# A change to a kernel

A Trainium2 kernel in raw Bass. Each change is traced through the code before it is run; then its result is given, and at the end why.

## The inputs

The reference program's inputs, by name, type and shape:

~~~text
L0_attn_x: float32 [2, 1024, 128]
L0_attn_W_kv_down: float32 [128, 128]
L0_attn_W_k_up: float32 [128, 128]
L0_attn_W_v_up: float32 [128, 128]
L0_attn_W_q: float32 [128, 128]
L0_attn_W_q_rope: float32 [128, 32]
L0_attn_W_k_rope: float32 [128, 32]
L0_attn_W_o: float32 [128, 128]
L0_ffn_gate_W: float32 [8, 128]
L0_ffn_w1_e: float32 [8, 128, 512]
L0_ffn_w3_e: float32 [8, 128, 512]
L0_ffn_w2_e: float32 [8, 512, 128]
L0_ffn_w1_s: float32 [8, 128, 64]
L0_ffn_w3_s: float32 [8, 128, 64]
L0_ffn_w2_s: float32 [8, 64, 128]
L1_attn_in_w: float32 [128, 512]
L1_attn_conv_w: float32 [256, 1, 4]
L1_attn_conv_b: float32 [256]
L1_attn_x_proj_w: float32 [256, 96]
L1_attn_dt_w: float32 [64, 256]
L1_attn_dt_b: float32 [256]
L1_attn_A_log: float32 [256, 16]
L1_attn_D: float32 [256]
L1_attn_out_w: float32 [256, 128]
L1_attn_norm_w: float32 [128]
L1_ffn_k0: bool [256, 512]
L1_ffn_k1: bool [512, 512]
L1_ffn_k2: bool [512, 128]
L1_ffn_s0: float32 []
L1_ffn_s1: float32 []
L1_ffn_s2: float32 []
~~~

## The kernel

This version passes the check below. Parts that the changes do not touch are left out, as marked.

~~~python
from contextlib import ExitStack, contextmanager
import concourse.bass as bass
from concourse import mybir
F32 = mybir.dt.float32
F32R = mybir.dt.float32r
BF16 = mybir.dt.bfloat16
U8 = mybir.dt.uint8
ALU = mybir.AluOpType
ACT = mybir.ActivationFunctionType
AX = mybir.AxisListType
P = 128
B, T, D = 2, 1024, 128
NT = T // P
NC = T // 512
NH, HD, DR = 16, 8, 32
GH = 4
NG = NH // GH
SCORE_SCALE = float(HD + DR) ** -0.5
E, F, NS = 8, 512, 8
NF = F // P
# ... lines 21 to 23 left out
ROPE_ROWS = 3 * DR
NOPE_ROW = ROPE_ROWS
MAX_ROW = NOPE_ROW + 3 * HD
UNITS = [(c, kt) for c in range(NC) for kt in range(4 * (c + 1))]
NU = len(UNITS)
# ... lines 29 to 31 left out
NST = 3
# ... lines 33 to 35 left out
def bits(ap):
    return ap.bitcast(F32)
@contextmanager
def stage(nc, of, *names):
    if of not in SEMAPHORES:
        SEMAPHORES[of] = {n: nc.alloc_semaphore(f"{of}_{n}") for n in names}
    sems = SEMAPHORES[of]
    with nc.Block() as block:
        yield block, sems
    for q in sems.values():
        nc.sync.sem_clear(q)
def passed(e, sem, value):
    if not isinstance(value, int) or value > 0:
        e.wait_ge(sem, value)
def tile(s, bank, k):
    return s.ps[:, bank + k // 4, P * (k % 4):P * (k % 4 + 1)]
# ... lines 52 to 56 left out
def allocate(nc, ctx):
# ... lines 58 to 61 left out
    s.ps = ctx.enter_context(nc.psum_tensor("banks", [P, 8, 512], F32))
    s.ident = sb("ident", [P, P])
# ... lines 64 to 67 left out
    s.xT = sb("xT", [P, T])
# ... lines 69 to 73 left out
    s.qk_dram = nc.dram_tensor("qk_scratch", [2, 2, P, T], F32, kind="Internal").ap()
    return s
def setup(nc, s, i):
# ... lines 77 to 91 left out
    s.cols = sb("cols", [P, 4, NHALF])
# ... lines 93 to 97 left out
    with ExitStack() as ctx:
# ... lines 99 to 108 left out
        attention_loads = [
            (s.ident[:, :], i["ident"]), (s.mask[:, :], i["mask"]), (w_rope[:, 0, :], i["L0_attn_W_q_rope"]),
# ... lines 111 to 116 left out
        plain_loads = [(w[:, :], i[f"L0_attn_{n}"]) for n, w in s.w.items()] + [
# ... lines 118 to 121 left out
            (s.cols[:, 0, :].rearrange("p (h o) -> p h o", o=1), col(i["L1_attn_conv_b"])),
            (s.cols[:, 1, :].rearrange("p (h o) -> p h o", o=1), col(i["L1_attn_dt_b"])),
            (s.cols[:, 2, :].rearrange("p (h o) -> p h o", o=1), col(i["L1_attn_D"])),
            (s.cols[:, 3, 0:1], i["L1_attn_norm_w"].rearrange("(p o) -> p o", o=1)),
        ]
        with stage(nc, "setup", "attention_loaded", "gate_loaded", "dense_loaded", "plain_loaded", "turned", "exped",
                   "diffed") as (block, q):
            @block.sync
            def _(sp):
                with nc.allow_non_contiguous_dma(reason="single columns"):
                    for loads, loaded in ((attention_loads, q["attention_loaded"]), (gate_loads, q["gate_loaded"]),
                                          (dense_loads, q["dense_loaded"]), (plain_loads, q["plain_loaded"])):
                        for dst, src in loads:
                            sp.dma_start(dst, src).then_inc(loaded, 16)
                sp.wait_ge(q["plain_loaded"], 16 * len(plain_loads))
            @block.tensor
            def _(pe):
                pe.wait_ge(q["attention_loaded"], 16 * len(attention_loads))
                pe.wait_ge(q["gate_loaded"], 16 * len(gate_loads))
                nc.tensor.transpose(s.ps[:, 0, 0:E], gate_w[:, :], s.ident[0:E, 0:E]).then_inc(q["turned"], 1)
# ... lines 142 to 146 left out
            def _(dve):
                nc.vector.memset(s.neghalf[:, :], -0.5)
                dve.wait_ge(q["attention_loaded"], 16 * len(attention_loads))
                nc.vector.tensor_copy(s.ident_b[:, :], s.ident[:, :])
                nc.vector.tensor_copy(s.mask_b[:, :], s.mask[:, :])
                h = DR // 2
                for n in range(3):
                    for w in range(2):
                        nc.vector.tensor_copy(s.w_rot[:, w, 0, n, :], w_rope[:, w, :])
                        nc.vector.tensor_scalar(s.w_rot[:, w, 1, n, 0:h], w_rope[:, w, h:DR], -1.0, None, ALU.mult)
# ... lines 157 to 159 left out
                dve.wait_ge(q["turned"], 1)
                nc.vector.tensor_copy(s.gate_wT[:, :], s.ps[:, 0, 0:E])
                dve.wait_ge(q["exped"], 1)
                nc.vector.tensor_scalar(s.a_neg[:, :, :], s.a_neg[:, :, :], -1.0, None, ALU.mult)
                dve.wait_ge(q["dense_loaded"], 16 * len(dense_loads))
                nc.vector.tensor_tensor(diff[:, :], k0[:, 0, :], k0[:, 1, :], ALU.subtract).then_inc(q["diffed"], 1)
                nc.vector.tensor_scalar(s.d1[:, :, :], k1[:, :, :], 2.0, -1.0, ALU.mult, ALU.add)
                nc.vector.tensor_scalar(s.d2[:, :, :], k2[:, :, :], 2.0, -1.0, ALU.mult, ALU.add)
                nc.vector.tensor_scalar(s.scales[:, 0:2], s.scales[:, 0:2], 2.0, None, ALU.mult)
                dve.wait_ge(q["diffed"], 1)
                nc.vector.tensor_scalar(s.d0[:, :], diff[:, :], 2.0, None, ALU.mult)
def layer_norm(nc, s, product, terms, source=None, out=None, turn=True):
    HT = NT // NC
    TURN_BANK = 6
    with stage(nc, "layer_norm", "source_ready", "product", "summed", "stats", "aggregated", "with_eps", "rstd_ready",
               "normed", "turned", "stored", "summed_y") as (block, q):
        def copies(act):
            if out is None and turn:
                for c in range(NC):
                    act.wait_ge(q["turned"], c + 1)
                    nc.scalar.copy(s.xT[:, 512 * c:512 * (c + 1)], s.ps[:, TURN_BANK + c, :])
        if source and source[0] == "scalar":
            @block.scalar
            def _(act):
                for c in range(NC):
# ... lines 185 to 191 left out
        def _(dve):
            if source and source[0] == "vector":
                for c in range(NC):
                    source[1](dve, q, c).then_inc(q["source_ready"], 1)
            for c in range(NC):
                tiles = range(HT * c, HT * (c + 1))
# ... lines 198 to 206 left out
                dve.wait_ge(q["aggregated"], HT * (c + 1))
                nc.vector.tensor_scalar(s.veps[:, HT * c:HT * (c + 1)], s.mv[:, HT * c:HT * (c + 1), 1], EPS, None, ALU.add)\
                    .then_inc(q["with_eps"], 1)
            for k in range(NT):
                if k % HT == 0:
                    dve.wait_ge(q["rstd_ready"], k // HT + 1)
                nc.vector.tensor_scalar(s.x[:, k, :], s.x[:, k, :], s.mv[:, k, 0:1], s.rstd[:, k:k + 1],
                                        ALU.subtract, ALU.mult).then_inc(q["normed"], 1)
        @block.gpsimd
        def _(pool):
            for c in range(NC):
                half = slice(HT * c, HT * (c + 1))
                pool.wait_ge(q["with_eps"], c + 1)
                passed(pool, q["rstd_ready"], c)
                nc.gpsimd.tensor_tensor(s.rstd[:, half], s.veps[:, half], s.neghalf[:, half], ALU.pow)\
                    .then_inc(q["rstd_ready"], 1)
        @block.tensor
        def _(pe):
            for c in range(NC):
                if source:
                    pe.wait_ge(q["source_ready"], c + 1)
                for k in range(HT * c, HT * (c + 1)):
                    mm = product(k)
                mm.then_inc(q["product"], 1)
            if out is None and turn:
                for k in range(NT):
                    pe.wait_ge(q["normed"], k + 1)
                    mm = nc.tensor.transpose(s.ps[:, TURN_BANK + k // HT, P * (k % HT):P * (k % HT + 1)], s.x[:, k, :],
                                             s.ident[:, :])
                    if k % HT == HT - 1:
                        mm.then_inc(q["turned"], 1)
        if out is not None:
            @block.sync
            def _(sp):
                for c in range(NC):
                    sp.wait_ge(q["normed"], HT * (c + 1))
                    sp.dma_start(out[512 * c:512 * (c + 1), :].rearrange("(k p) d -> p k d", p=P),
# ... lines 244 to 349 stand in the diff
    FIRST_RING = (5, 6, 7, 0, 1, 2, 3)
    LAG = 2
    NP = LAG + 2
    N = NG * NU
    LAST_MAX_UNIT = NU - 2
    slots = [(u, k) for u in range(LAST_MAX_UNIT) for k in range(3)]
    slot_cost = [unit_width(*UNITS[u])[1] * (2, 3, 4)[k] for u, k in slots]
    piece_cost = [60 + min(P * (i + 1), 512 * (h + 1)) - 512 * h for j, i, h in PIECES]
    share, m, spent = {}, 0, 0
    for n, slot in enumerate(slots):
        first = m
        while m < NPC and spent + piece_cost[m] / 2 <= sum(piece_cost) * sum(slot_cost[:n + 1]) / sum(slot_cost):
            spent += piece_cost[m]
            m += 1
        share[slot] = range(first, m)
    assert m == NPC
    def ring(n):
# ... lines 367 to 389 stand in the diff
                    sp.dma_start(bits(t.st[g % NST][0][MAX_ROW + r:MAX_ROW + r + 1, :, :])
                                 .rearrange("p h (i t) -> p (h i) t", t=P),
                                 bits(t.nmT[r][:, :])).then_inc(q["rows_loaded"], 16)
            def store(g, c):
                sp.wait_ge(q["evacuated"], NC * g + c + 1)
                for j in range(GH):
                    h = GH * g + j
                    sp.dma_start(t.den[NT * h + 4 * c:NT * h + 4 * (c + 1), :],
                                 t.pv[c][32 * j + HD:32 * j + HD + 1, :].rearrange("p (i t) -> p i t", t=P))\
# ... lines 399 to 413 stand in the diff
        @block.tensor
        def _(pe):
            def max_piece(g, m):
# ... lines 417 to 423 stand in the diff
                    pe.wait_ge(q["max_used"], before + 1)
                if g and m == 0:
                    pe.wait_ge(q["lo_copied"], g)
                k0 = 512 * h
                w = min(P * (i + 1), 512 * (h + 1)) - k0
                diagonal = i // 4 == h
                st = t.st[g % NST]
                mm = nc.tensor.matmul(ps[:, bank, 0:w], st[0][0:MAX_ROW, j, P * i:P * (i + 1)],
                                      st[1][0:MAX_ROW, j, k0:k0 + w], start=True, stop=not diagonal)
                if diagonal:
                    mm = nc.tensor.matmul(ps[:, bank, w - P:w], s.ident_b[:, :], s.mask_b[:, :], start=False, stop=True)
                mm.then_inc(q["max_ready"], 1)
            def max_turn(g):
                pe.wait_ge(q["combined"], g + 1)
                nc.tensor.transpose(ps[0:GH * NT, MAX_BANK, 0:P], t.nm[:, 0, :, :].rearrange("p h i -> p (h i)"),
                                    s.ident[:, :]).then_inc(q["max_turned"], 1)
            def scores(n, pair):
                g, u = n // NU, n % NU
                c, kt = UNITS[u]
                q0, w = unit_width(c, kt)
                st = t.st[g % NST]
                if u == 0 and pair == 0:
                    pe.wait_ge(q["rows_loaded"], 32 * (g + 1))
                if n:
                    pe.wait_ge(q["exp_done"], 2 * n - 1 + pair)
                for j in (2 * pair, 2 * pair + 1):
                    mm = nc.tensor.matmul(ps[:, j, 0:w], st[1][0:MAX_ROW + 2, j, P * kt:P * (kt + 1)],
                                          st[0][0:MAX_ROW + 2, j, q0:q0 + w], start=True, stop=True)
                mm.then_inc(q["scores_ready"], 1)
            def values(n):
                g, u = n // NU, n % NU
                c, kt = UNITS[u]
                q0, w = unit_width(c, kt)
                pe.wait_ge(q["exp_done"], 2 * (n + 1))
                if kt >= 4 * c:
                    pe.wait_ge(q["masked"], NT * g + kt + 1)
                if kt == 0:
                    pe.wait_ge(q["v_copied"], g + 1)
                    if n:
                        pe.wait_ge(q["evacuated"], NC * g + c)
                for j in range(GH):
                    mm = nc.tensor.matmul(ps[32 * j:32 * (j + 1), PV_BANK, q0 - 512 * c:q0 - 512 * c + w],
                                          t.vg[g % 2][:, kt, j, :], t.p[n % NP][:, j, 0:w],
                                          start=(kt == 0), stop=(kt == 4 * c + 3))
                mm.then_inc(q["pv_done"], 1)
# ... lines 469 to 471 left out
            for n in range(N + LAG):
                g, u = n // NU, n % NU
# ... lines 474 to 484 left out
        def _(act):
            def evacuate(g, c):
                act.wait_ge(q["pv_done"], NU * g + (4 if c == 0 else NU))
                if g:
                    act.wait_ge(stored[c], 32 * GH * g)
                nc.scalar.copy(t.pv[c][:, :], ps[:, PV_BANK, :]).then_inc(q["evacuated"], 1)
            for n in (1, 2):
                for w in range(2):
                    nc.scalar.copy(t.st[n][w][0:ROPE_ROWS, :, :], over_heads(t.rot_st[w])).then_inc(q["filled"], 1)
            for n in range(N):
                g, u = n // NU, n % NU
# ... lines 496 to 498 left out
                for pair in range(2):
                    act.wait_ge(q["scores_ready"], 2 * n + pair + 1)
# ... lines 501 to 508 left out
        def _(pool):
            def copy_v(g):
                if g >= 2:
                    pool.wait_ge(q["pv_done"], NU * (g - 1))
                nc.gpsimd.tensor_copy(t.vg[g % 2][:, :, :, :], t.v16[:, :, GH * g:GH * (g + 1), :]).then_inc(q["v_copied"], 1)
            copy_v(0)
            for g in range(NG):
                for u, (c, kt) in enumerate(UNITS):
                    if kt < 4 * c:
                        continue
                    n = NU * g + u
                    pool.wait_ge(q["exp_done"], 2 * (n + 1))
                    d = t.p[n % NP][:, :, 0:P]
                    nc.gpsimd.affine_select(out=d, in_=d, compare_op=ALU.is_ge, fill=0.0, base=0,
                                            pattern=[[0, GH], [1, P]], channel_multiplier=-1).then_inc(q["masked"], 1)
# ... lines 524 to 526 left out
        def _(dve):
            for g in range(NG):
# ... lines 529 to 538 left out
                nc.vector.tensor_tensor(t.nm[:, 0, :, 4:NT], t.nm[:, 0, :, 4:NT], t.nm[:, 1, :, 4:NT], ALU.min)\
                    .then_inc(q["combined"], 1)
                dve.wait_ge(q["max_turned"], g + 1)
                if g:
                    dve.wait_ge(q["rows_loaded"], 32 * g)
                nc.vector.tensor_copy(t.nmT[0][:, :], ps[0:GH * NT, MAX_BANK, 0:P]).then_inc(q["hi_copied"], 1)
                dve.wait_ge(q["hi_copied"], g + 1)
                nc.vector.tensor_tensor(t.nmT[1][:, :], ps[0:GH * NT, MAX_BANK, 0:P], bits(t.nmT[0][:, :]), ALU.subtract)\
                    .then_inc(q["lo_copied"], 1)
def attention_output(nc, s, t, i):
    ps = s.ps
    with stage(nc, "attention_output", "weights_loaded", "whi_done", "inverted") as (block, q):
        @block.sync
        def _(sp):
            load_weights(sp, t, i, 0, q["weights_loaded"])
        @block.scalar
        def _(act):
            act.wait_ge(q["weights_loaded"], 48)
            for m in range(3):
                nc.scalar.copy(t.w[0][0][:, m, :], t.raw[0][:, m, :]).then_inc(q["whi_done"], 1)
        @block.gpsimd
        def _(pool):
            pool.wait_ge(q["whi_done"], 1)
            nc.gpsimd.tensor_tensor(t.w[0][1][:, 0, :], t.raw[0][:, 0, :], bits(t.w[0][0][:, 0, :]), ALU.subtract)
        @block.vector
        def _(dve):
            nc.vector.reciprocal(t.rden[:, :], t.den[:, :]).then_inc(q["inverted"], 1)
            dve.wait_ge(q["whi_done"], 3)
            for m in range(1, 3):
                nc.vector.tensor_tensor(t.w[0][1][:, m, :], t.raw[0][:, m, :], bits(t.w[0][0][:, m, :]), ALU.subtract)
        @block.tensor
        def _(pe):
            pe.wait_ge(q["inverted"], 1)
            for k in range(NT):
                nc.tensor.matmul(ps[:, 2 + k // 4, P * (k % 4):P * (k % 4 + 1)], s.head_rows[:, k, :], t.rden[:, :],
                                 start=True, stop=True)
    def divide(dve, q, c):
        return nc.vector.tensor_tensor(t.oT[:, 512 * c:512 * (c + 1)], t.uT[:, 512 * c:512 * (c + 1)], ps[:, 2 + c, :], ALU.mult)
    layer_norm(nc, s, lambda k: nc.tensor.matmul(tile(s, 0, k), t.oT[:, P * k:P * (k + 1)], s.w["W_o"][:, :],
                                                 start=True, stop=True),
               lambda k: nc.vector.tensor_tensor(s.x[:, k, :], s.x[:, k, :], tile(s, 0, k), ALU.add),
               source=("vector", divide))
def multi_head_attention(nc, s, t, x_row, rope):
    with ExitStack() as ctx:
        def sb(name, shape, dt=F32):
            return ctx.enter_context(nc.sbuf_tensor(name, shape, dt))
        t.rope_dram = rope
        t.st = [[sb(f"stack{n}{w}", [P, GH, T], F32R) for w in "qk"] for n in range(NST)]
        t.v16 = sb("v16", [P, NT, NH, 32])
        t.rot_st = [sb(f"rot_st_{w}", [ROPE_ROWS, T], F32R) for w in "qk"]
        with ExitStack() as early:
            def sbe(name, shape, dt=F32):
                return early.enter_context(nc.sbuf_tensor(name, shape, dt))
            t.ckvT = sbe("ckvT", [P, T])
            t.cos, t.sin = sbe("cos", [ROPE_ROWS, T]), sbe("sin", [ROPE_ROWS, T])
# ... lines 594 to 600 stand in the diff
                return early.enter_context(nc.sbuf_tensor(name, shape, dt))
            t.vg = [sbe(f"vg{n}", [P, NT, GH, 32]) for n in range(2)]
            t.p = [sbe(f"probs{n}", [P, GH, 512]) for n in range(4)]
            t.nm = sbe("minus_max", [P, 2, GH, NT])
            t.nmT = [sbe(f"minus_max_turned{n}", [GH * NT, P], F32R) for n in range(2)]
            t.pv = [sbe(f"pv{c}", [P, 512]) for c in range(NC)]
            attention(nc, s, t)
NE = E + 1
GATING_STEPS = 19
LOGIT_BANK = 6
UNITS_OF_STEP = NC * NF
def step_weights(i, k):
    def rows(w):
        return w.rearrange("(c p) d -> p c d", p=P)
    if k == 0:
        return (i["L0_ffn_w1_s"].rearrange("n d f -> d n f"), i["L0_ffn_w3_s"].rearrange("n d f -> d n f"),
                rows(i["L0_ffn_w2_s"].rearrange("n f d -> (n f) d")))
    return i["L0_ffn_w1_e"][k - 1], i["L0_ffn_w3_e"][k - 1], rows(i["L0_ffn_w2_e"][k - 1])
def load_weights(sp, t, i, k, loaded):
    for m, w in enumerate(step_weights(i, k)):
        dst = t.raw[k % 2][:, m, :]
        if m == 2:
            dst = dst.rearrange("p (c d) -> p c d", c=NF)
        elif k == 0:
            dst = dst.rearrange("p (n f) -> p n f", n=NS)
        sp.dma_start(dst, w).then_inc(loaded, 16)
def gating(nc, s, t, dve, q):
    def over_experts(ap):
        return ap.rearrange("p (i o) -> p i o", o=1).broadcast_to([P, NT, E])
    tt, red = nc.vector.tensor_tensor, nc.vector.tensor_reduce
    logits = s.ps[:, LOGIT_BANK, 0:E * NT].rearrange("p (i e) -> p i e", e=E)
    prob, pick, left = t.prob[:, :, :], t.pick[:, :, :], t.left[:, :, :]
    done = iter(range(1, GATING_STEPS))
    def last():
        dve.wait_ge(q["gating_step"], next(done))
    dve.wait_ge(q["logits"], 1)
    red(t.m[:, :], logits, AX.X, ALU.max).then_inc(q["gating_step"], 1)
    last()
    tt(prob, logits, over_experts(t.m[:, :]), ALU.subtract).then_inc(q["gating_step"], 1)
# ... lines 640 to 642 left out
    red(t.m[:, :], prob, AX.X, ALU.add).then_inc(q["gating_step"], 1)
# ... lines 644 to 648 left out
    tt(prob, prob, over_experts(t.m[:, :]), ALU.mult).then_inc(q["gating_step"], 1)
# ... lines 650 to 653 left out
    for k in range(2):
# ... lines 655 to 661 left out
        tt(pick, pick, s.rank[:, :, :], ALU.mult).then_inc(q["gating_step"], 1)
# ... lines 663 to 669 left out
        if k == 0:
            last()
            nc.vector.scalar_tensor_tensor(left, t.chosen[0][:, :, :], -2.0, left, ALU.mult, ALU.add)\
# ... lines 673 to 675 left out
    tt(pick, t.chosen[0][:, :, :], t.chosen[1][:, :, :], ALU.add).then_inc(q["gating_step"], 1)
    yield
    last()
    nc.vector.scalar_tensor_tensor(t.gates[:, :, :], pick, 0.5, prob, ALU.mult, ALU.mult).then_inc(q["gating_step"], 1)
    assert next(done, None) is None
def experts(nc, s, t, i):
    ps = s.ps
    A, U, ACC = 0, 2, 4
# ... lines 684 to 686 left out
    with stage(nc, "experts", "weights_loaded0", "weights_loaded1", "gate_loaded0", "gate_loaded1", "whi_done",
               "wlo_done", "gated", "xghi_done", "xglo_done", "hidden_ready", "silu_done", "h_done", "hhi_done",
               "hlo_done", "acc_done", "xhi_done", "xlo_done", "logits", "gating_step", "exped", "turned", "rows",
# ... lines 690 to 692 left out
        def chunk(c):
            return slice(512 * c, 512 * (c + 1))
# ... lines 695 to 706 left out
        def _(sp):
            for k in range(1, NE):
                p = k % 2
                if k >= 3:
                    sp.wait_ge(q["wlo_done"], 3 * (k - 2))
                load_weights(sp, t, i, k, weights_loaded[p])
                if k == 1:
                    sp.wait_ge(q["rows"], 1)
                    sp.dma_start(s.gate_dram[:, :], t.gateT[:, :]).then_inc(q["gates_stored"], 16)
                    sp.wait_ge(q["gates_stored"], 16)
                if k >= 3:
                    sp.wait_ge(q["gated"], NC * (k - 2))
                sp.dma_start(t.gate[p][:, :], s.gate_dram[k - 1].partition_broadcast(P)).then_inc(gate_loaded[p], 16)
        @block.tensor
        def _(pe):
            def hidden(k, p, u):
                n = k * NUNIT + u
                c, f = u // NF, u % NF
                if f == 0 and not is_step(k, 0):
                    pe.wait_ge(q["xglo_done"], (k - 1) * NC + c + 1)
                if is_step(n, 0):
                    pe.wait_ge(q["xlo_done"], 1)
                passed(pe, q["silu_done"], n - 1)
                passed(pe, q["h_done"], n - 1)
                gated = (t.xhi, t.xlo) if is_step(k, 0) else (t.xghi[p], t.xglo[p])
                for bank, m, x in ((A, 0, (t.xhi, t.xlo)), (U, 1, gated)):
                    if u == 0 and not is_step(k, 0):
                        pe.wait_ge(q["wlo_done"], (k - 1) * 3 + m + 1)
                    w = [t.w[p][part][:, m, P * f:P * (f + 1)] for part in range(2)]
                    for g, (wp, xp) in enumerate(((0, 0), (0, 1), (1, 0))):
                        mm = nc.tensor.matmul(ps[:, bank + u % 2, :], w[wp], x[xp][:, chunk(c)],
                                              start=g == 0, stop=g == 2)
                mm.then_inc(q["hidden_ready"], 1)
            def out(k, p, u, first, last):
# ... lines 741 to 745 left out
                w = [t.w[p][part][:, 2, P * f:P * (f + 1)] for part in range(2)]
                for g, (wp, hp) in enumerate(((0, 0), (0, 1), (1, 0))):
                    mm = nc.tensor.matmul(ps[:, ACC + c, :], w[wp], t.h[hp][u % 4][:, :],
                                          start=first and f == 0 and g == 0, stop=last and f == NF - 1 and g == 2)
                mm.then_inc(q["acc_done"], 1)
            def turn_gates():
                pe.wait_ge(q["gating_step"], GATING_STEPS)
                for n in range(NT):
                    mm = nc.tensor.transpose(ps[0:E, LOGIT_BANK + n // 4, P * (n % 4):P * (n % 4 + 1)], t.gates[:, n, :],
                                             s.ident[:, :])
                mm.then_inc(q["turned"], 1)
# ... lines 757 to 765 left out
            for n in range(NT):
                mm = nc.tensor.matmul(ps[:, LOGIT_BANK, E * n:E * (n + 1)], s.xT[:, P * n:P * (n + 1)], s.gate_wT[:, :],
                                      start=True, stop=True)
            mm.then_inc(q["logits"], 1)
# ... lines 770 to 773 left out
        def _(act):
            def prepare(k, p, before):
                for m in range(3):
# ... lines 777 to 782 left out
                    nc.scalar.copy(t.w[p][0][:, m, :], t.raw[p][:, m, :]).then_inc(q["whi_done"], 1)
                    yield
                for c in range(NC):
                    act.wait_ge(q["gated"], (k - 1) * NC + c + 1)
                    nc.scalar.copy(t.xghi[p][:, chunk(c)], t.xg[:, chunk(c)]).then_inc(q["xghi_done"], 1)
# ... lines 788 to 793 left out
            def high(k, u):
# ... lines 795 to 797 left out
                nc.scalar.copy(t.h[0][u % 4][:, :], t.hf[u % 2][:, :]).then_inc(q["hhi_done"], 1)
            def units(k, p, pieces):
                for u in range(NUNIT):
# ... lines 801 to 803 left out
                    if is_step(k, 0) and u == TURN_UNIT + 1:
                        act.wait_ge(q["turned"], 1)
                        nc.scalar.copy(t.gateT[:, :], ps[0:E, LOGIT_BANK:LOGIT_BANK + 2, :]).then_inc(q["rows"], 1)
# ... lines 807 to 811 left out
            nc.scalar.copy(t.xhi[:, :], s.xT[:, :]).then_inc(q["xhi_done"], 1)
# ... lines 813 to 825 left out
        def _(dve):
            def gate_input(k, p, before):
                for c in range(NC):
                    if c == 0:
                        dve.wait_ge(gate_loaded[p], before * 16 + 16)
                    if not is_step(k, 1):
                        dve.wait_ge(q["xglo_done"], (k - 1) * NC + c - 1)
# ... lines 833 to 835 left out
            def prepare(k, p, before):
# ... lines 837 to 847 left out
                for c in range(NC):
                    dve.wait_ge(q["xghi_done"], (k - 1) * NC + c + 1)
# ... lines 850 to 853 left out
            def units(k, p, pieces):
                for u in range(NUNIT):
# ... lines 856 to 858 left out
                    if is_step(k, 0):
                        nc.vector.scalar_tensor_tensor(t.hf[u % 2][:, :], t.g[u % 2][:, :], 0.5 / NS, ps[:, U + u % 2, :],
                                                       ALU.mult, ALU.mult).then_inc(q["h_done"], 1)
# ... lines 862 to 871 left out
            nc.vector.tensor_tensor(t.xlo[:, :], s.xT[:, :], bits(t.xhi[:, :]), ALU.subtract).then_inc(q["xlo_done"], 1)
            next(gate_steps)
            schedule(dve, prepare, units)
def expert_output(nc, s, t):
    def copy(act, q, c):
        return nc.scalar.copy(t.accT[:, 512 * c:512 * (c + 1)], s.ps[:, 4 + c, :])
# ... lines 878 to 911 left out
def mixer_inputs(nc, s, t):
    ps = s.ps
    TURN_BANK, U_BANK, X_BANK, DT_BANK = 0, 2, 2, 4
    def cols(c):
        return slice(512 * c, 512 * (c + 1))
# ... lines 917 to 923 left out
    HT = NT // NC
    with stage(nc, "mixer_inputs", "step", "rms", "normed", "turned", "hT_ready", "u_done", "conv_start", "conv", "padded",
# ... lines 926 to 928 left out
        def _(dve):
            tt = nc.vector.tensor_tensor
            tt(t.ss[:, :], s.rstd[:, :], s.rstd[:, :], ALU.mult).then_inc(q["step"], 1)
            dve.wait_ge(q["step"], 1)
            tt(t.ss[:, :], t.ss[:, :], s.mv[:, :, 1], ALU.mult).then_inc(q["step"], 1)
            dve.wait_ge(q["step"], 2)
            nc.vector.tensor_scalar(t.ss[:, :], t.ss[:, :], EPS, None, ALU.add).then_inc(q["step"], 1)
            nc.vector.memset(bits(t.bc[0:DTR, :]), 0.0)
            dve.wait_ge(q["rms"], 1)
            for c in range(NC):
                half = slice(HT * c, HT * (c + 1))
# ... lines 940 to 943 left out
            for c in range(NC):
                for k in range(3):
                    for h in range(NHALF):
# ... lines 947 to 949 left out
                        nc.vector.scalar_tensor_tensor(t.conv[h][:, cols(c)], t.upad[h][:, 512 * c + k:512 * (c + 1) + k],
                                                       s.conv_w[:, h, k:k + 1], t.conv[h][:, cols(c)],
                                                       ALU.mult, ALU.add).then_inc(q["conv"], 1)
            for c in range(NC):
                dve.wait_ge(q["x_dbl"], c + 1)
                nc.vector.tensor_copy(t.dt[:, cols(c)], ps[0:DTR, X_BANK + c, :]).then_inc(q["dt_ready"], 1)
                nc.vector.tensor_copy(t.bc[DTR:P, cols(c)], ps[DTR:P, X_BANK + c, :]).then_inc(q["bc_hi"], 1)
# ... lines 957 to 974 left out
        def _(pe):
            for c in range(NC):
                pe.wait_ge(q["normed"], c + 1)
                for k in range(HT * c, HT * (c + 1)):
                    mm = nc.tensor.transpose(tile(s, TURN_BANK, k), t.h[:, k, :], s.ident[:, :])
                mm.then_inc(q["turned"], 1)
# ... lines 981 to 987 left out
            for c in range(NC):
                pe.wait_ge(q["u_ready"], NHALF * (c + 1))
                for h in range(NHALF):
                    mm = nc.tensor.matmul(ps[:, X_BANK + c, :], s.x_proj[:, h, :], t.u[h][:, cols(c)], start=h == 0,
                                          stop=h == NHALF - 1)
                mm.then_inc(q["x_dbl"], 1)
# ... lines 994 to 999 left out
        def _(act):
            def silus(c):
                for h in range(NHALF):
                    act.wait_ge(q["res_done"], NHALF * c + h + 1)
                    nc.scalar.activation(t.sres[h][:, cols(c)], res_bank(c, h), ACT.Silu).then_inc(q["res_read"], 1)
                for h in range(NHALF):
                    act.wait_ge(q["conv"], 6 * c + 5 + h)
                    nc.scalar.activation(t.u[h][:, cols(c)], t.conv[h][:, cols(c)], ACT.Silu).then_inc(q["u_ready"], 1)
            for c in range(NC):
                act.wait_ge(q["turned"], c + 1)
                nc.scalar.activation(t.hT[:, cols(c)], ps[:, TURN_BANK + c, :], ACT.Copy, scale=s.cols[:, 3, 0:1])\
                    .then_inc(q["hT_ready"], 1)
            for n, (c, h) in enumerate(HALVES):
# ... lines 1013 to 1015 left out
                nc.scalar.copy(t.upad[h][:, 3 + 512 * c:3 + 512 * (c + 1)], u_bank(c, h)).then_inc(q["conv_start"], 1)
# ... lines 1017 to 1019 left out
            for n, (c, h) in enumerate(HALVES):
# ... lines 1021 to 1023 left out
                nc.scalar.activation(t.dpos[h][:, cols(c)], z, ACT.Relu, bias=b).then_inc(q["parts"], 1)
# ... lines 1025 to 1028 left out
def scan(nc, s, t):
    ps = s.ps
    Y, BB, CC = 0, 4, 6
    def flat(bank):
        return ps[:, bank:bank + 2, :].rearrange("p c t -> p (c t)")
    with stage(nc, "scan", "b_ready", "c_ready", "c_copied", "decay", "input", "state", "weighted",
               "summed") as (block, q):
        @block.tensor
        def _(pe):
            def spread(bank, n):
                for c in range(NC):
                    mm = nc.tensor.matmul(ps[:, bank + c, :], s.bc_rows[:, n:n + 1].broadcast_to([P, P]),
                                          t.bc[:, 512 * c:512 * (c + 1)], start=True, stop=True)
                return mm
            def gather(n):
                for h in range(NHALF):
                    pe.wait_ge(q["weighted"], NHALF * n + h + 1)
                    for c in range(NC):
                        mm = nc.tensor.matmul(ps[:, Y + 2 * h + c, :], s.ident[:, :], t.w[h][n % 2][:, 512 * c:512 * (c + 1)],
                                              start=n == 0, stop=n == DS - 1)
                    mm.then_inc(q["summed"], 1)
# ... lines 1050 to 1061 left out
        def _(act):
            for n in range(DS):
# ... lines 1064 to 1071 left out
                nc.scalar.copy(t.c[n % 2][:, :], flat(CC)).then_inc(q["c_copied"], 1)
        @block.vector
        def _(dve):
            for n in range(DS):
                for h in range(NHALF):
# ... lines 1077 to 1079 left out
                    nc.vector.tensor_tensor(t.inp[h][:, :], t.du[h][:, :], flat(BB), ALU.mult).then_inc(q["input"], 1)
                for h in range(NHALF):
# ... lines 1082 to 1086 left out
                    nc.vector.tensor_tensor_scan(t.state[h][n % 2][:, :], t.decay[h][n % 2][:, :], t.inp[h][:, :], 0.0,
                                                 ALU.mult, ALU.add).then_inc(q["state"], 1)
# ... lines 1089 to 1099 left out
def mixer_output(nc, s, t):
    def gate(dve, q, c):
        half = slice(512 * c, 512 * (c + 1))
        for h in range(NHALF):
            nc.vector.scalar_tensor_tensor(t.du[h][:, half], t.u[h][:, half], s.cols[:, 2, h:h + 1], s.ps[:, 2 * h + c, :],
                                           ALU.mult, ALU.add).then_inc(q["summed_y"], 1)
# ... lines 1106 to 1109 left out
    def product(k):
        for h in range(NHALF):
            mm = nc.tensor.matmul(tile(s, 4, k), t.delta[h][:, P * k:P * (k + 1)], s.out_w[:, h, :],
# ... lines 1113 to 1137 left out
def second_layer_dense(nc, s, out_row):
    ps = s.ps
    with ExitStack() as ctx:
# ... lines 1141 to 1145 left out
        with stage(nc, "second_layer_dense", "x_hi", "x_lo", "product", "relu_done", "hi_done", "lo_done",
                   "out") as (block, q):
            @block.tensor
            def _(pe):
                for n in range(2 * NF):
                    layer, f = n // NF, n % NF
                    bank = 2 * (n % 4)
# ... lines 1153 to 1158 left out
                    for c in range(NC):
                        for kc in range(1 if layer == 0 else NF):
                            w = (s.d0[:, P * f:P * (f + 1)] if layer == 0 else s.d1[:, kc, P * f:P * (f + 1)])
                            for part in range(2):
                                x = xp[part][:, 512 * c:512 * (c + 1)] if layer == 0 else hp[0][part][:, kc, 512 * c:512 * (c + 1)]
                                mm = nc.tensor.matmul(ps[:, bank + c, :], w, x, start=kc == 0 and part == 0,
                                                      stop=kc == (0 if layer == 0 else NF - 1) and part == 1)
                    mm.then_inc(q["product"], 1)
# ... lines 1167 to 1175 left out
            def _(dve):
                nc.vector.tensor_copy(xp[0][:, :], s.xT[:, :]).then_inc(q["x_hi"], 1)
                dve.wait_ge(q["x_hi"], 1)
                nc.vector.tensor_tensor(xp[1][:, :], s.xT[:, :], bits(xp[0][:, :]), ALU.subtract).then_inc(q["x_lo"], 1)
                for n in range(2 * NF):
                    dve.wait_ge(q["relu_done"], n + 1)
                    hi, lo = hp[n // NF][0][:, n % NF, :], hp[n // NF][1][:, n % NF, :]
                    nc.vector.tensor_copy(hi, hf[n % 2][:, :]).then_inc(q["hi_done"], 1)
                    dve.wait_ge(q["hi_done"], n + 1)
                    nc.vector.tensor_tensor(lo, hf[n % 2][:, :], bits(hi), ALU.subtract).then_inc(q["lo_done"], 1)
        def product(k):
            for kc in range(NF):
                for part in range(2):
                    mm = nc.tensor.matmul(tile(s, 0, k), hp[1][part][:, kc, P * k:P * (k + 1)], s.d2[:, kc, :],
# ... lines 1190 to 1208 left out
def dump(nc, s, o):
    with stage(nc, "dump", "d") as (block, q):
        @block.sync
        def _(sp):
            sp.dma_start(o.rearrange("(i p) d -> p i d", p=P), s.x[:, :, :]).then_inc(q["d"], 16)
            sp.wait_ge(q["d"], 16)
# ... lines 1215 to 1252 left out
~~~

## The check

Each version is built for the chip and then run in the instruction-level simulator with its race detector on. The run must end, and the outputs must be finite and agree with the reference within bounds. A version can fail by a data race, a semaphore race, a deadlock, NaN or inf, wrong values, a read of memory that it has not written, or a refusal by the build. The simulator fills memory that was never written with NaN and refuses most reads of bytes that still belong to an earlier tile. The race detector takes semaphore waits and drains, with what follows from them, as order. Queue order serves between TensorE's matmuls and transposes, except in the row-tile case below; on another engine it does not order a compute instruction's write after an earlier compute instruction's read, whatever the distance. It also counts as data races, when nothing orders them, two engines on one PSUM bank and 32-partition quadrant, reads included; two matmuls from different row tiles of one tiling mode into one bank and quadrant; and two Pool instructions in which different Q7 cores both read or both write the same 16 partitions, the cores being counted from each operand's start partition. A wait on an engine's compute instruction covers its earlier compute instructions. Most reads of SBUF or PSUM bytes last written under another tensor's name are refused, padding included.

## Change 1, to the kernel above

~~~diff
--- before.py
+++ after.py
@@ -244,106 +244,151 @@
                                  s.x[:, HT * c:HT * (c + 1), :]).then_inc(q["stored"], 16)
                 sp.wait_ge(q["stored"], 16 * NC)
 def projections(nc, s, t, x_row):
-    with stage(nc, "projections", "x_loaded", "rope_loaded", "turned", "xT_ready", "ckv_done", "q_done", "rot_done", "ckv_ready",
-               "hi_ready", "lo_ready", "k_done", "v_done", "v_ready", "products",
-               "rotated", "rot_hi", "rot_lo", "stacked", "filled", "stored") as (block, q):
-        ps = s.ps
+    ps = s.ps
+    HT = NT // NC
+    def cols(c):
+        return slice(512 * c, 512 * (c + 1))
+    def bank(first, c):
+        return ps[:, first + c, :]
+    TURN, LATENT, Q, ROT_Q, ROT_Q2, K, ROT_K, ROT_K2, V = 0, 2, 4, 6, 0, 2, 4, 6, 0
+    with stage(nc, "projections", "x_loaded", "rope_loaded", "turned", "xT_ready", "ckv_done", "q_done", "rot_done",
+               "ckv_ready", "hi_ready", "lo_ready", "k_done", "v_done", "products", "rotated",
+               "rot_hi", "rot_lo", "stacked", "filled", "stored", "stacks_loaded") as (block, q):
         @block.sync
         def _(sp):
-            sp.dma_start(s.x[:, :, :], x_row.rearrange("(i p) d -> p i d", p=P)).then_inc(q["x_loaded"], 16)
+            for c in range(NC):
+                sp.dma_start(s.x[:, HT * c:HT * (c + 1), :], x_row[cols(c), :].rearrange("(i p) d -> p i d", p=P))\
+                    .then_inc(q["x_loaded"], 16)
             sp.dma_start(t.cos[:, :], t.rope_dram[0]).then_inc(q["rope_loaded"], 16)
             sp.dma_start(t.sin[:, :], t.rope_dram[1]).then_inc(q["rope_loaded"], 16)
             for w in range(2):
-                sp.wait_ge(q["hi_ready"], w + 1)
-                sp.dma_start(s.qk_dram[w, 0], bits(t.nope[w][0][:, :])).then_inc(q["stored"], 16)
-                sp.wait_ge(q["lo_ready"], w + 1)
-                sp.dma_start(s.qk_dram[w, 1], bits(t.nope[w][1][:, :])).then_inc(q["stored"], 16)
+                sp.wait_ge(q["lo_ready"], NC * (w + 1))
+                for part in range(2):
+                    sp.dma_start(s.qk_dram[w, part], bits(t.nope[w][part][:, :])).then_inc(q["stored"], 16)
             sp.wait_ge(q["stored"], 64)
+            sp.wait_ge(q["filled"], NST)
+            for g in range(NST):
+                load_stack(sp, s, t, g, q["stacks_loaded"])
+            sp.wait_ge(q["stacks_loaded"], 96 * NST)
         @block.tensor
         def _(pe):
-            pe.wait_ge(q["x_loaded"], 16)
-            for i in range(NT):
-                mm = nc.tensor.transpose(ps[:, i // 4, P * (i % 4):P * (i % 4 + 1)], s.x[:, i, :], s.ident[:, :])
-            mm.then_inc(q["turned"], 1)
-            def project(bank, rows, lhsT, rhs):
-                for c in range(NC):
-                    mm = nc.tensor.matmul(ps[0:rows, bank + c, :], lhsT, rhs[:, 512 * c:512 * (c + 1)],
-                                          start=True, stop=True)
-                return mm
+            def project(out, lhsT, rhs, c):
+                return nc.tensor.matmul(out, lhsT, rhs[:, cols(c)], start=True, stop=True)
             def rot(w, a):
                 return s.w_rot[:, w, a, :, :].rearrange("p r d -> p (r d)")
-            pe.wait_ge(q["xT_ready"], 1)
-            project(2, P, s.w["W_kv_down"][:, :], s.xT).then_inc(q["ckv_done"], 1)
-            project(4, P, s.w["W_q"][:, :], s.xT).then_inc(q["q_done"], 1)
-            project(6, ROPE_ROWS, rot(0, 0), s.xT)
-            project(0, ROPE_ROWS, rot(0, 1), s.xT).then_inc(q["rot_done"], 1)
-            pe.wait_ge(q["ckv_ready"], 1)
-            project(2, P, s.w["W_k_up"][:, :], t.ckvT).then_inc(q["k_done"], 1)
-            pe.wait_ge(q["products"], 2)
-            project(6, ROPE_ROWS, rot(1, 0), t.ckvT)
-            project(0, ROPE_ROWS, rot(1, 1), t.ckvT).then_inc(q["rot_done"], 1)
-            pe.wait_ge(q["lo_ready"], 1)
-            for i in range(NT):
-                mm = nc.tensor.matmul(ps[:, 4 + i // 4, P * (i % 4):P * (i % 4 + 1)], t.ckvT[:, P * i:P * (i + 1)],
-                                      s.w["W_v_up"][:, :], start=True, stop=True)
-            mm.then_inc(q["v_done"], 1)
+            pe.wait_ge(q["x_loaded"], 16 * NC)
+            for c in range(NC):
+                for k in range(HT * c, HT * (c + 1)):
+                    mm = nc.tensor.transpose(tile(s, TURN, k), s.x[:, k, :], s.ident[:, :])
+                mm.then_inc(q["turned"], 1)
+            for c in range(NC):
+                pe.wait_ge(q["xT_ready"], c + 1)
+                project(bank(LATENT, c), s.w["W_kv_down"][:, :], s.xT, c).then_inc(q["ckv_done"], 1)
+            for c in range(NC):
+                project(bank(Q, c), s.w["W_q"][:, :], s.xT, c).then_inc(q["q_done"], 1)
+            for c in range(NC):
+                project(bank(ROT_Q, c)[0:ROPE_ROWS, :], rot(0, 0), s.xT, c)
+                project(bank(ROT_Q2, c)[0:ROPE_ROWS, :], rot(0, 1), s.xT, c).then_inc(q["rot_done"], 1)
+            for c in range(NC):
+                pe.wait_ge(q["ckv_ready"], c + 1)
+                project(bank(K, c), s.w["W_k_up"][:, :], t.ckvT, c).then_inc(q["k_done"], 1)
+            for c in range(NC):
+                pe.wait_ge(q["lo_ready"], c + 1)
+                project(bank(ROT_K, c)[0:ROPE_ROWS, :], rot(1, 0), t.ckvT, c)
+                pe.wait_ge(q["products"], 2 * (c + 1))
+                project(bank(ROT_K2, c)[0:ROPE_ROWS, :], rot(1, 1), t.ckvT, c).then_inc(q["rot_done"], 1)
+            for c in range(NC):
+                for k in range(HT * c, HT * (c + 1)):
+                    mm = nc.tensor.matmul(tile(s, V, k), t.ckvT[:, P * k:P * (k + 1)], s.w["W_v_up"][:, :],
+                                          start=True, stop=True)
+                mm.then_inc(q["v_done"], 1)
         @block.scalar
         def _(act):
-            act.wait_ge(q["turned"], 1)
-            nc.scalar.copy(s.xT[:, :], ps[:, 0:2, :]).then_inc(q["xT_ready"], 1)
-            act.wait_ge(q["ckv_done"], 1)
-            nc.scalar.copy(t.ckvT[:, :], ps[:, 2:4, :]).then_inc(q["ckv_ready"], 1)
-            act.wait_ge(q["q_done"], 1)
-            nc.scalar.copy(t.nope[0][0][:, :], ps[:, 4:6, :]).then_inc(q["hi_ready"], 1)
-            act.wait_ge(q["k_done"], 1)
-            nc.scalar.copy(t.nope[1][0][:, :], ps[:, 2:4, :]).then_inc(q["hi_ready"], 1)
-            for w in range(2):
-                act.wait_ge(q["rotated"], w + 1)
-                nc.scalar.copy(t.rot_st[w][:, :], t.rot[w][:, :]).then_inc(q["rot_hi"], 1)
-                if w == 0:
-                    act.wait_ge(q["v_done"], 1)
-                    nc.scalar.copy(t.v16[:, :, :, 0:HD],
-                                   ps[:, 4:6, :].rearrange("p c (i h d) -> p (c i) h d", i=4, d=HD))
-                act.wait_ge(q["rot_lo"], w + 1)
+            def rotary_rows(w, c):
+                act.wait_ge(q["rotated"], NC * w + c + 1)
+                nc.scalar.copy(t.rot_st[w][:, cols(c)], t.rot[w][:, cols(c)]).then_inc(q["rot_hi"], 1)
+            def low_rows(w, c):
+                act.wait_ge(q["rot_lo"], NC * w + c + 1)
                 lo = slice(2 * DR, 3 * DR) if w == 0 else slice(DR, 2 * DR)
-                nc.scalar.copy(t.rot_st[w][lo, :], t.rot_lo[lo, :]).then_inc(q["stacked"], 1)
-            act.wait_ge(q["stacked"], 1)
+                nc.scalar.copy(t.rot_st[w][lo, cols(c)], t.rot[w][lo, cols(c)]).then_inc(q["stacked"], 1)
+            for c in range(NC):
+                act.wait_ge(q["turned"], c + 1)
+                nc.scalar.copy(s.xT[:, cols(c)], bank(TURN, c)).then_inc(q["xT_ready"], 1)
+            for c in range(NC):
+                act.wait_ge(q["ckv_done"], c + 1)
+                nc.scalar.copy(t.ckvT[:, cols(c)], bank(LATENT, c)).then_inc(q["ckv_ready"], 1)
+            for c in range(NC):
+                act.wait_ge(q["q_done"], c + 1)
+                nc.scalar.copy(t.nope[0][0][:, cols(c)], bank(Q, c)).then_inc(q["hi_ready"], 1)
+            rotary_rows(0, 0)
+            for c in range(NC):
+                act.wait_ge(q["k_done"], c + 1)
+                nc.scalar.copy(t.nope[1][0][:, cols(c)], bank(K, c)).then_inc(q["hi_ready"], 1)
+            rotary_rows(0, 1)
+            low_rows(0, 0)
+            low_rows(0, 1)
+            rotary_rows(1, 0)
+            rotary_rows(1, 1)
+            low_rows(1, 0)
+            low_rows(1, 1)
+            for c in range(NC):
+                act.wait_ge(q["v_done"], c + 1)
+                nc.scalar.copy(t.v16[:, HT * c:HT * (c + 1), :, 0:HD],
+                               bank(V, c).rearrange("p (i h d) -> p i h d", i=HT, d=HD))
+            act.wait_ge(q["stacked"], NC)
             nc.scalar.copy(t.st[0][0][0:ROPE_ROWS, :, :], over_heads(t.rot_st[0]))
         @block.vector
         def _(dve):
-            dve.wait_ge(q["hi_ready"], 1)
-            nc.vector.tensor_tensor(t.nope[0][1][:, :], ps[:, 4:6, :].rearrange("p c t -> p (c t)"),
-                                    bits(t.nope[0][0][:, :]), ALU.subtract).then_inc(q["lo_ready"], 1)
+            def low(w, c):
+                dve.wait_ge(q["hi_ready"], NC * w + c + 1)
+                nc.vector.tensor_tensor(t.nope[w][1][:, cols(c)], bank((Q, K)[w], c), bits(t.nope[w][0][:, cols(c)]),
+                                        ALU.subtract).then_inc(q["lo_ready"], 1)
+            def rotate(w, c):
+                n = NC * w + c
+                x, partner = (bank((ROT_Q, ROT_K)[w], c)[0:ROPE_ROWS, :], bank((ROT_Q2, ROT_K2)[w], c)[0:ROPE_ROWS, :])
+                dve.wait_ge(q["rot_done"], n + 1)
+                nc.vector.tensor_tensor(t.rot[w][:, cols(c)], x, t.cos[:, cols(c)], ALU.mult).then_inc(q["products"], 1)
+                if n >= NC:
+                    dve.wait_ge(q["rotated"], n - 1)
+                nc.vector.tensor_tensor(t.part[:, cols(c)], partner, t.sin[:, cols(c)], ALU.mult).then_inc(q["products"], 1)
+                dve.wait_ge(q["products"], 2 * (n + 1))
+                nc.vector.tensor_tensor(t.rot[w][:, cols(c)], t.rot[w][:, cols(c)], t.part[:, cols(c)], ALU.add)\
+                    .then_inc(q["rotated"], 1)
+            def rotary_low(w, c):
+                dve.wait_ge(q["rot_hi"], NC * w + c + 1)
+                nc.vector.tensor_tensor(t.rot[w][:, cols(c)], t.rot[w][:, cols(c)], bits(t.rot_st[w][:, cols(c)]),
+                                        ALU.subtract).then_inc(q["rot_lo"], 1)
+            low(0, 0)
+            low(0, 1)
             dve.wait_ge(q["rope_loaded"], 32)
-            for w in range(2):
-                dve.wait_ge(q["rot_done"], w + 1)
-                if w == 1:
-                    dve.wait_ge(q["rotated"], 1)
-                a, b = t.rot[w], t.rot_lo
-                nc.vector.tensor_tensor(a[:, :], ps[0:ROPE_ROWS, 6:8, :].rearrange("p c t -> p (c t)"), t.cos[:, :],
-                                        ALU.mult).then_inc(q["products"], 1)
-                if w == 1:
-                    dve.wait_ge(q["stacked"], 1)
-                nc.vector.tensor_tensor(t.part[:, :], ps[0:ROPE_ROWS, 0:2, :].rearrange("p c t -> p (c t)"), t.sin[:, :],
-                                        ALU.mult).then_inc(q["products"], 1)
-                dve.wait_ge(q["products"], 2 * (w + 1))
-                nc.vector.tensor_tensor(a[:, :], a[:, :], t.part[:, :], ALU.add).then_inc(q["rotated"], 1)
-                if w == 0:
-                    dve.wait_ge(q["hi_ready"], 2)
-                    nc.vector.tensor_tensor(t.nope[1][1][:, :], ps[:, 2:4, :].rearrange("p c t -> p (c t)"),
-                                            bits(t.nope[1][0][:, :]), ALU.subtract).then_inc(q["lo_ready"], 1)
-                dve.wait_ge(q["rot_hi"], w + 1)
-                nc.vector.tensor_tensor(b[:, :], a[:, :], bits(t.rot_st[w][:, :]), ALU.subtract).then_inc(q["rot_lo"], 1)
-            dve.wait_ge(q["stacked"], 2)
+            rotate(0, 0)
+            rotate(0, 1)
+            rotary_low(0, 0)
+            low(1, 0)
+            low(1, 1)
+            rotary_low(0, 1)
+            rotate(1, 0)
+            rotate(1, 1)
+            rotary_low(1, 0)
+            rotary_low(1, 1)
+            dve.wait_ge(q["stacked"], 2 * NC)
             nc.vector.tensor_copy(t.st[0][1][0:ROPE_ROWS, :, :], over_heads(t.rot_st[1]))
         @block.gpsimd
         def _(pool):
+            for n in range(NST):
+                passed(pool, q["filled"], n)
+                nc.gpsimd.memset(bits(t.st[n][1][NOPE_ROW:P, :, :]), 1.0).then_inc(q["filled"], 1)
+            pool.wait_ge(q["filled"], NST)
             nc.gpsimd.memset(t.v16[:, :, :, HD:32], 0.0).then_inc(q["filled"], 1)
-            for n in range(NST):
-                pool.wait_ge(q["filled"], n + 1)
-                nc.gpsimd.memset(bits(t.st[n][1][NOPE_ROW:P, :, :]), 1.0).then_inc(q["filled"], 1)
             pool.wait_ge(q["filled"], NST + 1)
             nc.gpsimd.memset(t.v16[:, :, :, HD:HD + 1], 1.0)
+def load_stack(sp, s, t, g, loaded):
+    for w in range(2):
+        for n in range(3):
+            part = ((0, 0, 1), (0, 1, 0))[w][n]
+            sp.dma_start(bits(t.st[g % NST][w][NOPE_ROW + HD * n:NOPE_ROW + HD * (n + 1), :, :]),
+                         s.qk_dram[w, part, GH * HD * g:GH * HD * (g + 1), :].rearrange("(h d) t -> d h t", d=HD))\
+                .then_inc(loaded, 16)
 def attention(nc, s, t):
     ps = s.ps
     PV_BANK, MAX_BANK, NMB = 4, 5, 3
@@ -367,23 +412,12 @@
         if n < NPC:
             return FIRST_RING[n % len(FIRST_RING)], n - len(FIRST_RING)
         return MAX_BANK + n % NMB, n - NMB if n >= NPC + NMB else NPC - 1
-    with stage(nc, "attention", "stack_loaded0", "stack_loaded1", "stack_loaded2", "filled", "rows_loaded",
+    with stage(nc, "attention", "stack_loaded", "filled", "rows_loaded",
                "v_copied", "max_ready", "max_used", "combined", "max_turned", "hi_copied", "lo_copied", "scores_ready",
                "exp_done", "masked", "pv_done", "evacuated", "stored0", "stored1") as (block, q):
         stored = (q["stored0"], q["stored1"])
-        stack_loaded = (q["stack_loaded0"], q["stack_loaded1"], q["stack_loaded2"])
         @block.sync
         def _(sp):
-            def load(g):
-                st = g % NST
-                if g >= NST:
-                    sp.wait_ge(q["scores_ready"], 2 * NU * (g - NST + 1))
-                for w in range(2):
-                    for r in range(3):
-                        half = ((0, 0, 1), (0, 1, 0))[w][r]
-                        sp.dma_start(bits(t.st[st][w][NOPE_ROW + HD * r:NOPE_ROW + HD * (r + 1), :, :]),
-                                     s.qk_dram[w, half, GH * HD * g:GH * HD * (g + 1), :]
-                                     .rearrange("(h d) t -> d h t", d=HD)).then_inc(stack_loaded[st], 16)
             def rows(g):
                 sp.wait_ge(q["lo_copied"], g + 1)
                 for r in range(2):
@@ -399,15 +433,14 @@
                         .then_inc(stored[c], 16)
                     sp.dma_start(t.uT[HD * h:HD * (h + 1), 512 * c:512 * (c + 1)],
                                  t.pv[c][32 * j:32 * j + HD, :]).then_inc(stored[c], 16)
-            for g in range(NST):
-                load(g)
             rows(0)
             for g in range(NG):
                 store(g, 0)
                 if g + 1 < NG:
                     rows(g + 1)
                 if g + NST < NG:
-                    load(g + NST)
+                    sp.wait_ge(q["scores_ready"], 2 * NU * (g + 1))
+                    load_stack(sp, s, t, g + NST, q["stack_loaded"])
                 store(g, 1)
             for c in range(NC):
                 sp.wait_ge(stored[c], 32 * GH * NG)
@@ -417,7 +450,8 @@
                 j, i, h = PIECES[m]
                 bank, before = ring(NPC * g + m)
                 if m == 0:
-                    pe.wait_ge(stack_loaded[g % NST], 96 * (g // NST + 1))
+                    if g >= NST:
+                        pe.wait_ge(q["stack_loaded"], 96 * (g - NST + 1))
                     if g in (1, 2):
                         pe.wait_ge(q["filled"], 2 * g)
                 if before >= 0:
@@ -594,7 +628,6 @@
             t.nope = [[sbe(f"{w}_{h}", [P, T], F32R) for h in ("hi", "lo")] for w in "qk"]
             t.rot = [sbe(f"rot_{w}", [ROPE_ROWS, T]) for w in "qk"]
             t.part = sbe("rot_part", [ROPE_ROWS, T])
-            t.rot_lo = sbe("rot_lo", [ROPE_ROWS, T], F32R)
             projections(nc, s, t, x_row)
         with ExitStack() as early:
             def sbe(name, shape, dt=F32):
~~~

### Trace

1. The hunks in diff order.
- Header: bank constants TURN 0, LATENT 2, Q 4, ROT_Q 6, ROT_Q2 0, K 2, ROT_K 4, ROT_K2 6, V 0; semaphore `v_ready` goes, `stacks_loaded` comes.
- SP: `s.x` loads in two halves; `nope` stores wait on `lo_ready`; all three stacks now load here.
- PE, ACT, DVE: work split by half `c`; `t.rot_lo` is replaced by writing in place into `t.rot`.
- Pool: stack memsets come first, then `v16`.
- `load_stack` becomes a module function.
- `attention`: `stack_loaded0..2` become one `stack_loaded`; the first three loads go; the load of g=3 and PE's wait change.
- `multi_head_attention`: `rot_lo` is no longer allocated.

2. Loads of x. `x_row[cols(c), :]` is 512 rows, rearranged to [128, 4, 128], matching `s.x[:, 4c:4c+4, :]`. Both DMAs add to `x_loaded`. Could PE start on a mixed count? It waits for `16 * NC` = 32, the total. The Trainium skill's DMA page warns that two in-flight DMAs sharing a semaphore make partial counts meaningless; only the total is used here.

3. PSUM banks 0 and 1. Transposes k=0..3 fill bank 0, k=4..7 bank 1, with `turned` 1 and 2. ACT reads bank c after `turned` c+1. Can ROT_Q2 overwrite bank c too early? PE waited `xT_ready` 1 and 2 in the latent loop, and that increment sits on the ACT copy. V then reuses banks 0 and 1, whose reader is the second product of `rotate(0, c)`. The ROT_K loop at c=1 waits `products` >= 4, which is that product for c=1, so both banks are free. ACT reads V bank c after `v_done` c+1, while PE is at most on the other bank.

4. Banks 2 and 3. K writes bank 2+c after `ckv_ready` c+1, ACT's read of the latent bank. ACT reads K at `k_done` c+1; DVE `low(1, c)` reads the same bank after `hi_ready` 3+c, hence after ACT. Nothing writes them again in this stage.

5. Banks 4 to 7. Does ROT_K collide with DVE's read of Q? PE waits `lo_ready` c+1; that increment is on `low(0, c)`, which itself waited `hi_ready` c+1, so ACT and DVE are both done with bank 4+c. ROT_K2 into 6+c waits `products` 2 then 4; the even counts cover both products of `rotate(0, c)`. `rot_done` rides on the second matmul of each pair and covers the first. The PSUM page's bank-by-quadrant rule is therefore kept by semaphores on the producing instructions.

6. Is there a cycle? ACT runs xT 0,1; ckvT 0,1; q-hi 0,1; rotary(0,0) on `rotated` 1; k-hi 0,1; rotary(0,1) on `rotated` 2; low on `rot_lo` 1,2; then w=1. DVE runs low(0,·), rotate(0,0), rotate(0,1), rotary_low(0,0) on `rot_hi` 1, low(1,0) on `hi_ready` 3, low(1,1) on 4, rotary_low(0,1) on `rot_hi` 2, rotate(1,·) on `rot_done` 3,4, then rotary_low(1,·) on `rot_hi` 3,4. Before `rot_done` 3, PE needs only `ckv_ready`, `lo_ready` 1 and `products` 2. Before `k_done` it needs only `ckv_ready`. ACT's k-hi therefore completes, then DVE's low(1,·), then the rest. Each wait is answered by something earlier in these lists.

7. Same-engine hazards on `t.part` and `t.rot`. For n=2, `part` columns 0 are rewritten after `rotated` >= 1, the add of n=0 that read them; n=3 waits for 2. The add waits `products` 2(n+1), so its inputs have landed. The VectorE page says the drain does not make such a read safe, and a wait is present each time.

8. Does the in-place `rotary_low` destroy values still wanted? ACT's full-row copy reads `t.rot` columns c and increments `rot_hi`; DVE waits on exactly that count, NC*w+c+1. ACT's `low_rows` reads the remainder after `rot_lo`, and writes `rot_st` rows 64:96 (w=0) or 32:64 (w=1), which DVE has finished reading. The remainder is held in F32 and rounded by the ACT copy into F32R, so the stacked value stays the low part. The operands are the same shapes in SBUF, starting at partition 0.

9. `stacked` rises only on ACT: 1,2 for w=0 and 3,4 for w=1. ACT's broadcast of `rot_st[0]` waits 2; DVE's of `rot_st[1]` waits 4. Both are complete counts.

10. Stores. SP waits `lo_ready` 2 then 4. This covers both low halves, and the high halves through DVE's `hi_ready` waits. Four DMAs give `stored` 64, awaited before any stack load, so the DRAM write precedes its read.

11. Pool and stacks. Memsets of `st[n][1][96:128]` are chained by `passed(pool, q["filled"], n)` for n=1,2. Pool waits 3 before the `v16` memset and 4 before the ones column. Could different cores overlap on partitions 96–127 with `v16`? Those waits order them. SP's wait `filled` >= 3 precedes the DMAs into rows 96..119, so ones cannot land over data; ACT and DVE write rows 0:96 of `st[0]`, disjoint. `v16` columns 0:8 (ACT) and 8:32 (Pool) are disjoint as well.

12. Attention without the early waits. PE for g=0..2 no longer waits for loads; does anything else order them? SP waited 96*3 = 288 (six DMAs each) before the previous block ended, and the block boundary stands between. `load_stack` writes 96..119 of both tensors with parts (0,0,1) and (0,1,0), the old mapping. Rope rows of stacks 1 and 2 keep `filled` 2g.

13. The load of g=3. NG = 4, so only loop g=0 issues it, after `scores_ready` 2*NU, the end of group 0, the last reader of `st[0]`; its place between `rows(1)` and `store(0, 1)` is the old one. PE at g=3 waits 96*(3-3+1) = 96, exactly six DMAs. The semaphore is used up before the block ends.

14. V copy: 512 columns rearranged with i=4, d=8 leave h=16, matching `v16[:, 4c:4c+4, :, 0:8]`. SBUF shrinks by `rot_lo`. The omitted lines show no further use of it that can be checked.

15. No fault was found. The riskiest new access is the in-place remainder in `t.rot`, closed by `dve.wait_ge(q["rot_hi"], NC * w + c + 1)`; next is PE's unguarded first stack read, closed by `sp.wait_ge(q["stacks_loaded"], 96 * NST)` and the block end. The forecast is a pass.

Verdict before the run: it passes the check (chance of passing: 88 in 100).

### Result

The version passed the check.

## Why change 1 passed

A near version failed with a data race:

~~~text
RaceCondition: Single-core race (core 0)
WRITE(stack0k) without proper synchronization with prior op WRITE(stack0k) which is Pool instruction #5, but this WRITE is only synchronized with Pool instructions through #4. The current op is SDMA packets on HWDGE queue of SP (qSPDynamicHW) engines 0,1,2,3,4,5,6,7 (#41 on engine 0).
Prior Instruction I-335 :  PL Memset out=[dt.float32@stack0k_set+393216:[[4096, 32], [1, 4096]]] mode=Const constant=1065353216  update:S[projections_filled]++1
[cut]
~~~

From that version to this one:

~~~diff
--- before.py
+++ after.py
@@ -267,4 +267,5 @@
                     sp.dma_start(s.qk_dram[w, part], bits(t.nope[w][part][:, :])).then_inc(q["stored"], 16)
             sp.wait_ge(q["stored"], 64)
+            sp.wait_ge(q["filled"], NST)
             for g in range(NST):
                 load_stack(sp, s, t, g, q["stacks_loaded"])
~~~

The change moves the first three stack loads from `attention` into `projections`, beside the Pool memsets of the same rows. In the kernel before it, `load(g)` ran in the later `attention` stage, so the end of the `projections` block stood between memset and DMA. Now that protection is gone for these loads.

Pool sets `t.st[n][1][NOPE_ROW:P, :, :]`, partitions 96 to 127, to 1.0; `load_stack` then writes rows 96 to 119 of the same tensor. `sp.wait_ge(q["stored"], 64)` orders the loads after `nope` work, not after Pool. The added `sp.wait_ge(q["filled"], NST)` does: only Pool raises `filled` in this stage, and its three stack memsets bring it to 3 before the `v16` memset may start.

The near version differs by that one line alone. Its message names the pair: a DMA write of `stack0k` on SP's queue against Pool's memset I-335. That memset's offset 393216 is 96 × 4096, the start of row 96, with 32 partitions of 4096 elements and `projections_filled` as its semaphore. The rule is the checker's and the message's: a DMA write over bytes that another engine wrote needs an order made by semaphore waits or drains. Whether the ones would land late on a chip is not run.

The trace in hindsight. Step 11 decided it: "SP's wait `filled` >= 3 precedes the DMAs into rows 96..119", the one line by which the near version differs. Step 15 ranks the `t.rot` reuse and PE's first stack read as riskiest instead; the near run shows the stack memset was a real hazard.

Step 6 is false twice. "Before `k_done` it needs only `ckv_ready`" and "PE needs only `ckv_ready`, `lo_ready` 1 and `products` 2" both omit `x_loaded` 32 and `xT_ready` 1 and 2, which PE awaits earlier; no cycle follows.

Step 12 rests on the block's end ordering engines, whose code is not printed. The pass settles, for the simulator, the bank reuse, the in-place remainder and the g=3 load.

To carry over. When a DMA load moves into the stage that also initialises its destination, list every engine writing those rows and find the semaphore wait on the issuing queue that covers each, since the old stage boundary no longer does.
